# A change to a kernel

A Trainium2 kernel in raw Bass. Each change is traced through the code before it is run; then its result is given, and at the end why.

## The inputs

From the reference program:

~~~python
kernel_name = 'mk_metaformer_d1_conv_nchw128_r4_4e395d'
_drawn_inputs = setup_inputs
def setup_inputs(seed: int=0):
    np.random.seed(seed)
    _w = jnp.asarray
    def _rec_inputs():
        import jax
        import jax.numpy as jnp
        _gk = jax.random.key(seed)
        x = -7.109e-05 + 0.9999 * jax.random.normal(jax.random.fold_in(_gk, 1), (8, 32, 64, 64), jnp.float32)
        return x
    x = _rec_inputs()
    def _L0_conv_setup():
        import jax, jax.numpy as jnp
        import numpy as np
        HEADS = 4
        WS = 8
        EPS = 1e-06
        key = jax.random.key(seed)
        k1, k2, k3 = jax.random.split(key, 3)
        B, C, H, W = (8, 32, 64, 64)
        x = jax.random.normal(k1, (B, C, H, W), dtype=jnp.float32)
        norm_w = jnp.ones((C,), dtype=jnp.float32)
        norm_b = jnp.zeros((C,), dtype=jnp.float32)
        qkv_w = jax.random.normal(k2, (3 * C, C), dtype=jnp.float32) * C ** (-0.5)
        qkv_b = jnp.zeros((3 * C,), dtype=jnp.float32)
        proj_w = jax.random.normal(k3, (C, C), dtype=jnp.float32) * C ** (-0.5)
        proj_b = jnp.zeros((C,), dtype=jnp.float32)
        return {'x': x, 'norm_w': norm_w, 'norm_b': norm_b, 'qkv_w': qkv_w, 'qkv_b': qkv_b, 'proj_w': proj_w, 'proj_b': proj_b}
    _L0_conv_all = _L0_conv_setup()
    _L0_conv_in = {k: v for k, v in _L0_conv_all.items() if k in ('norm_w', 'norm_b', 'qkv_w', 'qkv_b', 'proj_w', 'proj_b')}
    del _L0_conv_all
    def _L0_ffn_setup():
        import jax, jax.numpy as jnp
        import numpy as np
        B, N, D, C, E, K = (8, 2048, 32, 32, 8, 2)
        key = jax.random.key(seed)
        k0, k1, k2 = jax.random.split(key, 3)
        x = jax.random.normal(k0, (B, N, D), dtype=jnp.float32)
        router_w = jax.random.normal(k1, (D, E), dtype=jnp.float32) * 0.05
        router_b = jnp.zeros((E,), dtype=jnp.float32)
        expert_w = jax.random.normal(k2, (E, D, C), dtype=jnp.float32) * (1.0 / np.sqrt(D))
        expert_b = jnp.zeros((E, C), dtype=jnp.float32)
        return {'x': x, 'router_w': router_w, 'router_b': router_b, 'expert_w': expert_w, 'expert_b': expert_b}
    _L0_ffn_all = _L0_ffn_setup()
    _L0_ffn_in = {k: v for k, v in _L0_ffn_all.items() if k in ('router_w', 'router_b', 'expert_w', 'expert_b')}
    del _L0_ffn_all
    return {'x': x, 'L0_conv_norm_w': _L0_conv_in['norm_w'], 'L0_conv_norm_b': _L0_conv_in['norm_b'], 'L0_conv_qkv_w': _L0_conv_in['qkv_w'], 'L0_conv_qkv_b': _L0_conv_in['qkv_b'], 'L0_conv_proj_w': _L0_conv_in['proj_w'], 'L0_conv_proj_b': _L0_conv_in['proj_b'], 'L0_ffn_router_w': _L0_ffn_in['router_w'], 'L0_ffn_router_b': _L0_ffn_in['router_b'], 'L0_ffn_expert_w': _L0_ffn_in['expert_w'], 'L0_ffn_expert_b': _L0_ffn_in['expert_b']}
def setup_inputs(seed=0):
    import zlib
    import numpy as np
    out = dict(_drawn_inputs(seed))
    spreads = {'L0_conv_norm_w': (1.0, 0.2),
     'L0_conv_norm_b': (0.0, 0.1),
     'L0_conv_qkv_b': (0.0, 0.1),
     'L0_conv_proj_b': (0.0, 0.1),
     'L0_ffn_router_b': (0.0, 0.1),
     'L0_ffn_expert_b': (0.0, 0.1)}
    factors = {}
    for name, (base, spread) in spreads.items():
        noise = np.random.default_rng([zlib.crc32(name.encode()), seed]).standard_normal(out[name].shape)
        drawn = base * np.exp(spread * noise) if base else spread * noise
        out[name] = jnp.asarray(drawn.astype(out[name].dtype))
    for name, factor in factors.items():
        out[name] = (out[name] * factor).astype(out[name].dtype)
    return out
~~~

## The kernel

This version passes the check below. Parts that the changes do not touch are left out, as marked.

~~~python
from contextlib import ExitStack
import concourse.bass as bass
from concourse import mybir
B, C, H, W = 8, 32, 64, 64
HEADS, WS, E = 4, 8, 8
D = C // HEADS
TOK = WS * WS
NW = W // WS
P = 128
IMG = P // C
GROUPS = B // IMG
CHUNK = WS * W
BANDS = H // WS
CHUNKS = GROUPS * BANDS
QUAD = 4
QUADS = CHUNKS // QUAD
PAIRS = IMG // 2
HALVES = HEADS // 2
SPLITS = 3
SCALE = float(D) ** -0.5
EPS_CONV, EPS_FFN, EPS_INST = 1e-6, 1e-5, 1e-6
WEIGHTS = (("c_centre", (P,)), ("c_mean", (C,)), ("c_spread", (QUAD, P)), ("c_eps", (3,)),
# ... lines 23 to 26 left out
FAR = -3.0e38
F32 = mybir.dt.float32
BF16 = mybir.dt.bfloat16
ALU = mybir.AluOpType
ACT = mybir.ActivationFunctionType
AX = mybir.AxisListType
def metaformer_block(nc, io):
    x_v = io["x"].rearrange("(g b) c y x -> g (b c) (y x)", b=IMG)
    out_v = io["out"].rearrange("(g b) c (n y) x -> (b c) g n (y x)", b=IMG, y=WS)
    with ExitStack() as ctx:
        def sb(name, shape, dt=F32):
            return ctx.enter_context(nc.sbuf_tensor(name, shape, dt))
        def sem(name):
            return ctx.enter_context(nc.semaphore(name))
        stage = sb("stage", [P, CHUNKS * CHUNK])
        x_win = sb("x_win", [P, CHUNKS * CHUNK])
        act_all = sb("act_all", [P, CHUNKS * CHUNK])
# ... lines 44 to 47 left out
        t_norm = x_win
# ... lines 49 to 51 left out
        out_sb = sb("out_sb", [P, 2, CHUNK])
# ... lines 53 to 78 left out
        const, at = {}, 0
# ... lines 80 to 91 left out
        bank = [ctx.enter_context(nc.psum_tensor(f"bank{i}", [P, 512], F32)) for i in range(8)]
# ... lines 93 to 98 left out
        def norm_sems(tag):
            return {n: sem(f"{tag}_{n}") for n in
                    ("centred_ps", "squared", "var_ps", "std_ready", "rstd_ready", "rstd_ps", "normed")}
        ln1, ln2 = norm_sems("ln1"), norm_sems("ln2")
# ... lines 103 to 119 left out
        shifted_done = sem("shifted_done")
# ... lines 121 to 128 left out
        x2_done = sem("x2_done")
        logits_ps = sem("logits_ps")
        gate_step = sem("gate_step")
# ... lines 132 to 135 left out
        scaled_done = sem("scaled_done")
        y_step = sem("y_step")
        summed = sem("summed")
        stored = sem("stored")
        out_free = sem("out_free")
        XC, NORMED, X2, SH, EXP, OT, SC, Y, SUM, OUT, ONE = 2, 2, 3, 2, 2, 2, 2, 4, 2, 2, 1
        GATE_OPS = 26
        block = ctx.enter_context(nc.Block())
        @block.sync
        def _(sp):
            per = BANDS // QUAD
            for q in range(QUADS):
                sp.dma_start(stage[:, q * QUAD * CHUNK:(q + 1) * QUAD * CHUNK],
                             x_v[q // per, :, (q % per) * QUAD * CHUNK:(q % per + 1) * QUAD * CHUNK]
                             ).then_inc(x_loaded[q], 16)
            def move_gates(ats):
                for j, at in enumerate(ats):
                    for s in range(SPLITS):
                        sp.dma_start(gate_rows[32 * s:32 * s + 32, bass.ds(at, CHUNK)],
                                     gate_parts[32 * j:32 * j + 32, s, :]).then_inc(gates_in[j], 16)
            def repeat_tokens(at, pair):
                for b in range(IMG):
                    for e in range(IMG):
                        sp.dma_start(x_rep[32 * e:32 * e + 32, pair, b, :, :].rearrange("p j n -> p (j n)"),
                                     t_norm[32 * b:32 * b + 32, bass.ds(at, 2 * CHUNK)]).then_inc(x_rep_in[pair], 16)
            first = [j * CHUNK for j in range(QUAD)]
            sp.wait_ge(ln2["normed"], QUAD + NORMED)
            repeat_tokens(first[0], 0)
            repeat_tokens(first[2], 1)
            sp.wait_ge(filled, 4)
            sp.wait_ge(gate_step, GATE_OPS + ONE)
            move_gates(first)
            with sp.Fori(0, QUADS - 1) as q:
                used0 = sp.snap(q * QUAD + (2 + SUM))
                split, used1 = sp.snap(q * GATE_OPS + (2 * GATE_OPS + ONE)), sp.snap(q * QUAD + (4 + SUM))
                ats = [sp.snap(q * (QUAD * CHUNK) + (QUAD + j) * CHUNK) for j in range(QUAD)]
                sp.wait_ge(summed, used0)
                repeat_tokens(ats[0], 0)
                sp.wait_ge(gate_step, split)
                move_gates(ats)
                sp.wait_ge(summed, used1)
                repeat_tokens(ats[2], 1)
        @block.gpsimd
        def _(pool):
            pool.sem_inc(out_free, OUT)
            pool.memset(v_flat, 0.0).then_inc(filled, 1)
            pool.wait_ge(filled, 1)
            for b in range(2):
                pool.memset(v_cols[b * 64:b * 64 + 64, :, :, b, 1, :].rearrange("p u g d -> p (u g) d"),
                            1.0).then_inc(filled, 1)
                pool.wait_ge(filled, 2 + b)
            for q in range(QUADS):
                pool.wait_ge(x_loaded[q], 16)
                with pool.Fori(q * QUAD, (q + 1) * QUAD) as c:
                    pool.tensor_copy(
                        x_win[:, bass.ds(c * CHUNK, CHUNK)].rearrange("p (win y x) -> p win y x", win=NW, y=WS),
                        stage[:, bass.ds(c * CHUNK, CHUNK)].rearrange("p (y win x) -> p win y x", win=NW, y=WS),
                    ).then_inc(x_win_ready, 1)
            pool.memset(gate_rows[:, :], 0.0).then_inc(filled, 1)
            with pool.Fori(0, QUADS // 2) as i:
                for u in range(2):
                    for j in range(QUAD):
                        c = i * (2 * QUAD) + (u * QUAD + j)
                        pool.wait_ge(summed, c + 1 + SUM)
                        pool.dma_start(out_v[:, bass.ds(i, 1), u * QUAD + j, :].rearrange("p a n -> p (a n)"),
                                       out_sb[:, j % 2, :]).then_inc(stored, 16)
                        pool.wait_ge(stored, c * 16 + 16)
                        pool.sem_inc(out_free, 1)
        def cols(half):
            return slice(0, CHUNK) if half is None else slice(half * CHUNK // 2, (half + 1) * CHUNK // 2)
        def centre(pe, sems, quad, j, source, half=None):
            c = quad * QUAD + j
            if half != 1:
                pe.wait_ge(sems["squared"], c + 1)
            one = nc.tensor.matmul(bank[j % 2][:, cols(half)], const["c_centre"][:, :], source(c, half),
                                   start=True, stop=True)
            if half != 0:
                one.then_inc(sems["centred_ps"], 1)
        def variances(pe, sems, quad, at=2):
            pe.wait_ge(sems["std_ready"], quad + ONE)
            pe.wait_ge(sems["squared"], quad * QUAD + (QUAD + XC))
            for j in range(QUAD):
                last = nc.tensor.matmul(bank[at][32 * j:32 * j + 32, :], const["c_mean"][:, :], squares[:, j, :],
                                        start=True, stop=True)
            last.then_inc(sems["var_ps"], 1)
        def spread(pe, sems, quad, j, banks, half=None):
            c = quad * QUAD + j
            if j == 0:
                pe.wait_ge(sems["rstd_ready"], quad + (1 + ONE))
            if half != 1:
                pe.wait_ge(sems["normed"], c + (1 + NORMED - len(banks)))
            one = nc.tensor.matmul(bank[banks[j % len(banks)]][:, cols(half)], const["c_spread"][:, j, :],
                                   rstd[:, cols(half)], start=True, stop=True)
            if half != 0:
                one.then_inc(sems["rstd_ps"], 1)
        def square(act, sems, quad, j, target):
            c = quad * QUAD + j
            act.wait_ge(sems["centred_ps"], c + 1)
            nc.scalar.activation(target[:, bass.ds(c * CHUNK, CHUNK)], bank[j % 2][:, :], ACT.Copy)
            if j == 0:
                act.wait_ge(sems["var_ps"], quad + ONE)
            nc.scalar.activation(squares[:, j, :], bank[j % 2][:, :], ACT.Square).then_inc(sems["squared"], 1)
        def deviations(act, sems, quad, eps, at=2):
            act.wait_ge(sems["var_ps"], quad + (1 + ONE))
            act.wait_ge(sems["rstd_ready"], quad + ONE)
            nc.scalar.activation(std[:, :], bank[at][:, :], ACT.Sqrt, bias=eps).then_inc(sems["std_ready"], 1)
        def reciprocals(dve, sems, quad):
            dve.wait_ge(sems["std_ready"], quad + (1 + ONE))
            dve.wait_ge(sems["rstd_ps"], quad * QUAD + ONE)
            nc.vector.reciprocal(rstd[:, :], std[:, :]).then_inc(sems["rstd_ready"], 1)
        def normalise(dve, sems, quad, j, target, banks):
            c = quad * QUAD + j
            at = bass.ds(c * CHUNK, CHUNK)
            dve.wait_ge(sems["rstd_ps"], c + (1 + ONE))
            nc.vector.tensor_tensor(target[:, at], target[:, at], bank[banks[j % len(banks)]][:, :],
                                    ALU.mult).then_inc(sems["normed"], 1)
        LN1_BANKS, LN2_BANKS, LN2_FIRST = (3, 4), (3, 0, 1), (3, 1, 2)
        @block.tensor
        def _(pe):
            for s, k in ((proj_ps, ONE), (ln1["var_ps"], ONE), (ln2["var_ps"], ONE),
                         (ln1["rstd_ps"], ONE), (ln2["rstd_ps"], ONE)):
                pe.sem_inc(s, k)
            pe.sem_inc(y_step, Y)
            def natural(c, half):
                return stage[:, bass.ds(c * CHUNK, CHUNK)].rearrange("p (y win x) -> p win y x", win=NW, y=WS)
            pe.wait_ge(first_loaded, 16)
            for q in range(2):
                pe.wait_ge(x_loaded[q], 16)
                for j in range(QUAD):
                    centre(pe, ln1, q, j, natural)
                variances(pe, ln1, q)
            for q in range(2, QUADS):
                pe.wait_ge(x_loaded[q], 16)
            with pe.Fori(0, QUADS - 2) as q:
                for j in range(QUAD):
                    spread(pe, ln1, q, j, LN1_BANKS)
                    centre(pe, ln1, q + 2, j, natural)
                variances(pe, ln1, q + 2)
            pe.wait_ge(weights_loaded, 16)
            nc.tensor.matmul(bank[7][:, 0:1], const["c_wp"][:, :], const["c_vb"][:, :],
                             start=True, stop=True).then_inc(bias_ps, 1)
            def queries(m):
                pe.wait_ge(x_cur_ready, m + 1)
                pe.wait_ge(x2_done, m + 1)
                nc.tensor.matmul(bank[0][:, :], const["c_wq"][:, :], x_cur[:, :],
                                 start=True, stop=True).then_inc(q_ps, 1)
            def keys(m):
                pe.wait_ge(q_done, m + 1)
                nc.tensor.matmul(bank[0][:, :], const["c_wk"][:, :], x_cur[:, :],
                                 start=True, stop=True).then_inc(k_ps, 1)
            def values(m, first=False):
                if not first:
                    pe.wait_ge(v_done, m * 2)
                for w in range(NW):
                    for hl in range(2):
                        last = nc.tensor.matmul(bank[1][64 * hl:64 * hl + 64, w * 64:w * 64 + 64],
                                                x_cur[:, w * TOK:w * TOK + TOK], const["c_wv"][:, hl, :],
                                                start=True, stop=True)
                last.then_inc(v_ps, 1)
            def score(m, u, w):
                if w == 0:
                    pe.wait_ge(q_masks, m + 1)
                    pe.wait_ge(k_masks, m + 1)
                pe.wait_ge(shifted_done, m * NW + (w + 1))
                for p in range(PAIRS):
                    last = nc.tensor.matmul(bank[2 + w % 2][:, p * 256:p * 256 + 256],
                                            q_img[:, u, w, 2 * p:2 * p + 2, :].rearrange("p b t -> p (b t)"),
                                            k_head[:, u, :, w * TOK:w * TOK + TOK], start=True, stop=True)
                last.then_inc(score_ps, 1)
            def turn(n, w):
                pe.wait_ge(shifted_done, n * NW + (w + 1 + SH))
                pe.wait_ge(exp_done, n * NW + (w + 1))
                for k in range(PAIRS * HALVES):
                    last = nc.tensor.transpose(bank[4 + w % 2][:, k * P:k * P + P],
                                               shifted[:, w % 4, k * P:k * P + P], const["c_ident"][:, :])
                last.then_inc(turned_ps, 1)
            def weigh(n, u, w):
                if w == 0:
                    pe.wait_ge(v_done, n * 2 + 2)
                if w % 4 == 0:
                    pe.wait_ge(o_turned, n * 2 + (w // 4 + 1))
                pe.wait_ge(exp_done, n * NW + (w + 1 + EXP))
                for b in range(IMG):
                    for hh in range(HALVES):
                        at, k = hh * 256 + (w % 4) * TOK, (b // 2) * HALVES + hh
                        last = nc.tensor.matmul(
                            bank[6 + w // 4][32 * b:32 * b + 32, at:at + TOK],
                            v_cols[:, u, (w * IMG + b) * HALVES + hh, :, :, :].rearrange("p b n d -> p (b n d)"),
                            probs[:, w % 4, k * P + (b % 2) * TOK:k * P + (b % 2) * TOK + TOK],
                            start=True, stop=True)
                last.then_inc(pv_ps, 1)
            def project(n, k_waits):
                pe.wait_ge(o_back, n * 2 + 2)
                pe.wait_ge(k_done, k_waits)
                nc.tensor.matmul(bank[0][:, :], const["c_wp"][:, :], o_chan[:, :],
                                 start=True, stop=True).then_inc(proj_ps, 1)
            def tokens(c, half):
                at = cols(half)
                return act_all[:, bass.ds(c * CHUNK + at.start, at.stop - at.start)]
            def chunk(m, u, first=False, final=False):
                for w in range(NW):
                    score(m, u, w)
                    if not final:
                        if w == 1:
                            queries(m + 1)
                        if w == 2:
                            keys(m + 1)
                    if w >= 2:
                        turn(m, w - 2)
                    elif not first:
                        turn(m - 1, w - 2 + NW)
                    if w >= 3:
                        weigh(m, u, w - 3)
                    elif not first:
                        weigh(m - 1, 1 - u, w - 3 + NW)
                    if w == 4 and not final:
                        values(m + 1)
                    if final and w == 1:
                        pe.wait_ge(x2_done, CHUNKS - 2 + X2)
                    if final and w == 2:
                        pe.wait_ge(v_done, CHUNKS * 2)
                    if final and 1 <= w < 1 + QUAD:
                        centre(pe, ln2, 0, w - 1, tokens)
                    if final and w == 5:
                        variances(pe, ln2, 0, at=1)
                    if w == 6 and not first:
                        project(m - 1, CHUNKS if final else m + 2)
            for j in range(QUAD):
                spread(pe, ln1, QUADS - 2, j, LN1_BANKS)
            queries(0)
            for j in range(QUAD):
                spread(pe, ln1, QUADS - 1, j, LN1_BANKS)
            keys(0)
            values(0, first=True)
            pe.wait_ge(biases_ready, 1)
            chunk(0, 0, first=True)
            with pe.Fori(0, CHUNKS // 2 - 1) as i:
                chunk(i * 2 + 1, 1)
                chunk(i * 2 + 2, 0)
            chunk(CHUNKS - 1, 1, final=True)
            turn(CHUNKS - 1, NW - 2)
            weigh(CHUNKS - 1, 1, NW - 3)
            turn(CHUNKS - 1, NW - 1)
            weigh(CHUNKS - 1, 1, NW - 2)
            for j in range(3):
                spread(pe, ln2, 0, j, LN2_FIRST)
            weigh(CHUNKS - 1, 1, NW - 1)
            spread(pe, ln2, 0, 3, LN2_FIRST)
            def router(quad, j, half=None):
                if j == 0 and half != 1:
                    pe.wait_ge(ln2["normed"], quad * QUAD + (QUAD + NORMED))
                    pe.wait_ge(ln2["std_ready"], quad + (1 + ONE))
                at = cols(half)
                one = nc.tensor.matmul(bank[2][:, at], const["c_router"][:, j, :],
                                       t_norm[:, bass.ds((quad * QUAD + j) * CHUNK + at.start, at.stop - at.start)],
                                       start=(j == 0), stop=(j == QUAD - 1), skip_group_check=True)
                if j == QUAD - 1 and half != 0:
                    one.then_inc(logits_ps, 1)
            def spread_gates(quad, j, k):
                at = (quad * QUAD + j) * CHUNK
                pe.wait_ge(scaled_done, (quad * QUAD + j) * 8 + (k + 1))
                nc.tensor.matmul(bank[4 + k % 2][:, :], gate_sel[:, k * P:(k + 1) * P], gate_rows[:, bass.ds(at, CHUNK)],
                                 start=True, stop=True).then_inc(gate_ps, 1)
            def expert(quad, j, k):
                eh, b = k // IMG, k % IMG
                pe.wait_ge(scaled_done, (quad * QUAD + j) * 8 + (k + 1 + SC))
                nc.tensor.matmul(bank[6 + j % 2][32 * b:32 * b + 32, :], const["c_we"][:, eh, :],
                                 scaled[:, k % 4, :], start=False, stop=(eh == 1),
                                 skip_group_check=True).then_inc(y_step, 1)
            def next_norm(quad, at):
                if at < 2 * QUAD:
                    centre(pe, ln2, quad, at // 2, tokens, half=at % 2)
                if at == 9:
                    pe.wait_ge(gate_step, (quad - 1) * GATE_OPS + (1 + ONE))
                    variances(pe, ln2, quad)
                if 0 <= at - 13 < 2 * QUAD:
                    spread(pe, ln2, quad, (at - 13) // 2, LN2_BANKS, half=(at - 13) % 2)
                if 0 <= at - 23 < 2 * QUAD:
                    router(quad, (at - 23) % QUAD, half=(at - 23) // QUAD)
            def mixture(quad, norm_next=False):
                for j in range(QUAD):
                    pe.wait_ge(gates_in[j], quad * (SPLITS * 16) + SPLITS * 16)
                    pe.wait_ge(summed, quad * QUAD + (j + 1))
                    nc.tensor.matmul(bank[6 + j % 2][:, :], const["c_eb"][:, j, :],
                                     gate_f32[:, bass.ds(quad * CHUNK, CHUNK)],
                                     start=True, stop=False, skip_group_check=True)
                    for k in range(2 * IMG):
                        spread_gates(quad, j, k)
                        if k >= 1:
                            expert(quad, j, k - 1)
                        if norm_next:
                            next_norm(quad + 2, j * 2 * IMG + k)
                    expert(quad, j, 2 * IMG - 1)
            for j in range(QUAD):
                router(0, j)
            pe.wait_ge(x2_done, CHUNKS - 1 + X2)
            project(CHUNKS - 1, CHUNKS)
            pe.wait_ge(x2_done, CHUNKS + X2)
            for j in range(QUAD):
                centre(pe, ln2, 1, j, tokens)
            pe.wait_ge(gate_step, 1 + ONE)
            variances(pe, ln2, 1)
            for j in range(QUAD):
                spread(pe, ln2, 1, j, LN2_BANKS)
            for j in range(QUAD):
                router(1, j)
            with pe.Fori(0, QUADS - 2) as q:
                mixture(q, norm_next=True)
            mixture(QUADS - 2)
            mixture(QUADS - 1)
        @block.scalar
        def _(act):
            for sems in (ln1, ln2):
                act.sem_inc(sems["squared"], XC)
                act.sem_inc(sems["std_ready"], ONE)
            act.sem_inc(exp_done, EXP)
            act.dma_start(weights[:, 0:first_cols], io["weights"][:, 0:first_cols]).then_inc(first_loaded, 16)
            act.dma_start(weights[:, first_cols:], io["weights"][:, first_cols:]).then_inc(weights_loaded, 16)
            act.dma_start(gate_in, io["gate_sel"]).then_inc(gate_in_loaded, 16)
            act.wait_ge(first_loaded, 16)
            def first_norm(quad):
                for j in range(QUAD):
                    square(act, ln1, quad, j, act_all)
                deviations(act, ln1, quad, const["c_eps"][:, 0:1])
            first_norm(0)
            first_norm(1)
            with act.Fori(0, QUADS - 2) as q:
                first_norm(q + 2)
            def instance_deviation(g):
                act.wait_ge(inst_step, g * 4 + 1)
                nc.scalar.activation(inst[:, 0, g:g + 1], moments[:, g, 1:2], ACT.Sqrt, bias=const["c_eps"][:, 2:3]
                                     ).then_inc(inst_std, 1)
            def current(m):
                nc.scalar.activation(x_cur[:, :], act_all[:, bass.ds(m * CHUNK, CHUNK)], ACT.Identity,
                                     bias=inst_t[:, bass.ds(m, 1)], scale=inst_s[:, bass.ds(m, 1)]
                                     ).then_inc(x_cur_ready, 1)
            def copy_queries(m):
                act.wait_ge(q_ps, m + 1)
                act.wait_ge(q_masks, m)
                nc.scalar.activation(q_sb[:, :], bank[0][:, :], ACT.Identity, bias=qb_scaled[:, 0:1],
                                     scale=SCALE).then_inc(q_done, 1)
            def copy_keys(m):
                act.wait_ge(k_ps, m + 1)
                act.wait_ge(k_masks, m)
                nc.scalar.activation(k_sb[:, :], bank[0][:, :], ACT.Identity,
                                     bias=const["c_kb"][:, 0:1]).then_inc(k_done, 1)
            def mask_queries(m, u, b):
                if b == 0:
                    act.wait_ge(q_done, m + 1)
                one = nc.scalar.activation(q_img[:, u, :, b, :], q_sb[:, :].rearrange("p (win t) -> p win t", win=NW),
                                           ACT.Copy, scale=const["c_masks"][:, b:b + 1])
                if b == IMG - 1:
                    one.then_inc(q_masks, 1)
            def mask_keys(m, u, h):
                if h == 0:
                    act.wait_ge(k_done, m + 1)
                one = nc.scalar.activation(k_head[:, u, h, :], k_sb[:, :], ACT.Copy,
                                           scale=const["c_masks"][:, IMG + h:IMG + h + 1])
                if h == HEADS - 1:
                    one.then_inc(k_masks, 1)
            def copy_values(m, u):
                act.wait_ge(v_ps, m + 1)
                for hl in range(2):
                    nc.scalar.activation(v_cols[64 * hl:64 * hl + 64, u, :, hl, 0, :],
                                         bank[1][64 * hl:64 * hl + 64, :].rearrange("p (g d) -> p g d", d=D),
                                         ACT.Copy).then_inc(v_done, 1)
            def exps(n, w):
                act.wait_ge(turned_ps, n * NW + (w + 1))
                nc.scalar.activation(probs[:, w % 4, :], bank[4 + w % 2][:, :], ACT.Exp).then_inc(exp_done, 1)
            def chunk(m, u, first=False, final=False):
                for w in range(NW):
                    if w >= 2:
                        exps(m, w - 2)
                    elif not first:
                        exps(m - 1, w - 2 + NW)
                    if not final:
                        if w == 0:
                            current(m + 1)
                        if w == 1:
                            copy_queries(m + 1)
                        if w == 2:
                            copy_keys(m + 1)
                        for k in range(2):
                            if w in (3, 4):
                                mask_queries(m + 1, 1 - u, 2 * (w - 3) + k)
                            if w in (5, 6):
                                mask_keys(m + 1, 1 - u, 2 * (w - 5) + k)
                        if w == 7:
                            copy_values(m + 1, 1 - u)
                    if final and 1 <= w < 1 + QUAD:
                        square(act, ln2, 0, w - 1, t_norm)
                    if final and w == 6:
                        deviations(act, ln2, 0, const["c_eps"][:, 1:2], at=1)
            instance_deviation(0)
            act.wait_ge(affine_ready, 1)
            current(0)
            copy_queries(0)
            act.wait_ge(x_win_ready, CHUNKS)
            for b in range(IMG):
                mask_queries(0, 0, b)
            copy_keys(0)
            for h in range(HEADS):
                mask_keys(0, 0, h)
            act.wait_ge(filled, 3)
            copy_values(0, 0)
            instance_deviation(1)
            chunk(0, 0, first=True)
            with act.Fori(0, CHUNKS // 2 - 1) as i:
                chunk(i * 2 + 1, 1)
                chunk(i * 2 + 2, 0)
            chunk(CHUNKS - 1, 1, final=True)
            exps(CHUNKS - 1, NW - 2)
            exps(CHUNKS - 1, NW - 1)
            def layer_norm(quad):
                for j in range(QUAD):
                    square(act, ln2, quad, j, t_norm)
                deviations(act, ln2, quad, const["c_eps"][:, 1:2])
            def gate_exps(quad):
                act.wait_ge(gate_step, quad * GATE_OPS + (10 + ONE))
                nc.scalar.activation(small[:, 5, :], small[:, 4, :], ACT.Exp).then_inc(gate_exp, 1)
            layer_norm(1)
            gate_exps(0)
            with act.Fori(0, QUADS - 2) as q:
                layer_norm(q + 2)
                gate_exps(q + 1)
            gate_exps(QUADS - 1)
        @block.vector
        def _(dve):
            for s, k in ((ln1["normed"], NORMED), (ln2["normed"], NORMED), (x2_done, X2), (o_turned, OT),
                         (shifted_done, SH), (scaled_done, SC), (summed, SUM), (gate_step, ONE),
                         (ln1["rstd_ready"], ONE), (ln2["rstd_ready"], ONE)):
                dve.sem_inc(s, k)
            def statistics(quad):
                for j in range(QUAD):
                    c = quad * QUAD + j
                    dve.wait_ge(ln1["normed"], c + (1 + NORMED))
                    nc.vector.bn_stats(stats[:, bass.ds(c, 1), :].rearrange("p a s -> p (a s)"),
                                       act_all[:, bass.ds(c * CHUNK, CHUNK)]).then_inc(stats_done, 1)
            def instance_norm(g):
                dve.wait_ge(stats_done, (g + 1) * BANDS)
                nc.vector.bn_aggr(moments[:, g, :], stats[:, g * BANDS:(g + 1) * BANDS, :]
                                  .rearrange("p n s -> p (n s)")).then_inc(inst_step, 1)
                dve.wait_ge(inst_std, g + 1)
                nc.vector.reciprocal(inst[:, 1, g:g + 1], inst[:, 0, g:g + 1]).then_inc(inst_step, 1)
                dve.wait_ge(inst_step, g * 4 + 2)
                nc.vector.tensor_scalar(inst[:, 2, g:g + 1], inst[:, 1, g:g + 1], const["c_nw"][:, 0:1], None,
                                        ALU.mult).then_inc(inst_step, 1)
                dve.wait_ge(inst_step, g * 4 + 3)
                nc.vector.tensor_tensor(inst[:, 3, g:g + 1], moments[:, g, 0:1], inst[:, 2, g:g + 1],
                                        ALU.mult).then_inc(inst_step, 1)
                dve.wait_ge(inst_step, g * 4 + 4)
                at = slice(g * BANDS, (g + 1) * BANDS)
                nc.vector.tensor_copy(inst_s[:, at], inst[:, 2, g:g + 1].to_broadcast([P, BANDS]))
                nc.vector.tensor_scalar(inst_t[:, at], inst[:, 3, g:g + 1].to_broadcast([P, BANDS]),
                                        -1.0, const["c_nb"][:, 0:1], ALU.mult, ALU.add).then_inc(affine_ready, 1)
            def first_norm(quad):
                for j in range(QUAD):
                    normalise(dve, ln1, quad, j, act_all, LN1_BANKS)
            reciprocals(dve, ln1, 0)
            with dve.Fori(0, QUADS - 2) as q:
                first_norm(q)
                reciprocals(dve, ln1, q + 1)
                statistics(q)
            dve.wait_ge(weights_loaded, 16)
            nc.vector.tensor_scalar(qb_scaled[:, :], const["c_qb"][:, :], SCALE, None, ALU.mult)
            instance_norm(0)
            first_norm(QUADS - 2)
            reciprocals(dve, ln1, QUADS - 1)
            statistics(QUADS - 2)
            first_norm(QUADS - 1)
            dve.wait_ge(bias_ps, 1)
            nc.vector.tensor_tensor(proj_bias[:, :], bank[7][:, 0:1], const["c_pb"][:, :],
                                    ALU.add).then_inc(biases_ready, 1)
            statistics(QUADS - 1)
            instance_norm(1)
            dve.wait_ge(gate_in_loaded, 16)
            nc.vector.tensor_copy(gate_sel[:, :], gate_in)
            def shift(m, w):
                dve.wait_ge(score_ps, m * NW + (w + 1))
                t = bank[2 + w % 2][:, :].rearrange("p (g k) -> p g k", k=TOK)
                nc.vector.tensor_reduce(neg_max[:, w % 4, :], t, AX.X, ALU.max, negate=True).then_inc(max_done, 1)
                dve.wait_ge(max_done, m * NW + (w + 1))
                nc.vector.tensor_tensor(shifted[:, w % 4, :].rearrange("p (g k) -> p g k", k=TOK), t,
                                        neg_max[:, w % 4, :].unsqueeze(2).to_broadcast([P, PAIRS * HEADS, TOK]),
                                        ALU.add).then_inc(shifted_done, 1)
            def outputs(n, hf):
                dve.wait_ge(pv_ps, n * NW + (4 * hf + 4))
                t = o_tok[:, hf, :, :]
                nc.vector.transpose(t.rearrange("p g c -> p (g c)"), bank[6 + hf][:, :]).then_inc(o_turned, 1)
                dve.wait_ge(o_turned, n * 2 + (hf + 1 + OT))
                nc.vector.reciprocal(o_rden[:, hf, :], t.rearrange("p g (b n d) -> p (g b) n d", b=2, n=2)[:, :, 1, 0]
                                     ).then_inc(o_recip, 1)
                dve.wait_ge(o_recip, n * 2 + (hf + 1))
                for p in range(PAIRS):
                    last = nc.vector.tensor_tensor(
                        o_norm[:, hf, :, p * 16:p * 16 + 16].rearrange("p g (b d) -> p g b d", b=2),
                        t[:, p * 8:p * 8 + 8, :].rearrange("p g (b n d) -> p g b n d", b=2, n=2)[:, :, :, 0, :],
                        o_rden[:, hf, p * 16:p * 16 + 16].rearrange("p (g b) -> p g b", b=2).unsqueeze(3)
                        .to_broadcast([P, 8, 2, D]), ALU.mult)
                last.then_inc(o_normed, 1)
                dve.wait_ge(o_normed, n * 2 + (hf + 1))
                dve.wait_ge(proj_ps, n + ONE)
                nc.vector.transpose(o_chan[:, hf * 256:hf * 256 + 256],
                                    o_norm[:, hf, :, :].rearrange("p g c -> p (g c)")).then_inc(o_back, 1)
            def residual(n):
                dve.wait_ge(proj_ps, n + 1 + ONE)
                at = bass.ds(n * CHUNK, CHUNK)
                nc.vector.scalar_tensor_tensor(out=act_all[:, at], in0=bank[0][:, :], scalar=proj_bias[:, 0:1],
                                               in1=x_win[:, at], op0=ALU.add, op1=ALU.add).then_inc(x2_done, 1)
            def chunk(m, u, first=False, final=False):
                for w in range(NW):
                    shift(m, w)
                    if w == 3 and not first:
                        outputs(m - 1, 1)
                    if w == NW - 1 and not final:
                        if not first:
                            residual(m - 1)
                        outputs(m, 0)
            chunk(0, 0, first=True)
            with dve.Fori(0, CHUNKS // 2 - 1) as i:
                chunk(i * 2 + 1, 1)
                chunk(i * 2 + 2, 0)
            chunk(CHUNKS - 1, 1, final=True)
            reciprocals(dve, ln2, 0)
            residual(CHUNKS - 2)
            for j in range(QUAD):
                normalise(dve, ln2, 0, j, t_norm, LN2_FIRST)
            outputs(CHUNKS - 1, 0)
            outputs(CHUNKS - 1, 1)
            residual(CHUNKS - 1)
            def wide(k):
                return small[:, k, :].unsqueeze(2).to_broadcast([P, CHUNK // E, E])
            def g(t):
                return t.rearrange("p (g e) -> p g e", e=E)
            v = nc.vector
            rank8 = const["c_rank"][:, :].unsqueeze(1).to_broadcast([P, CHUNK // E, E])
            best, second, best_rank, second_rank, gap, e_gap, total, p_best, p_second = range(9)
            def gates(quad, n, first=False):
                if n == 0:
                    dve.wait_ge(logits_ps, quad + 1)
                else:
                    dve.wait_ge(gate_step, quad * GATE_OPS + (n + ONE))
                if n == 0:
                    one = v.tensor_scalar(logit, bank[2][:, :], const["c_rb"][:, 0:1], None, ALU.add)
                elif n == 1:
                    one = v.transpose(logit_t, logit)
# ... lines 682 to 723 left out
                elif n == 22:
                    if not first:
                        for j in range(QUAD):
                            dve.wait_ge(gates_in[j], quad * (SPLITS * 16))
# ... lines 728 to 732 left out
                else:
                    one = v.tensor_tensor(gate_parts[:, 2, :], g_a, gate_parts[:, 1, :], ALU.subtract)
                one.then_inc(gate_step, 1)
            def mixture(quad, gate_next=False, norm_next=False):
                for j in range(QUAD):
                    c = quad * QUAD + j
                    if j % 2 == 0:
                        dve.wait_ge(x_rep_in[j // 2], quad * (IMG * IMG * 16) + IMG * IMG * 16)
                    for k in range(2 * IMG):
                        n = j * 2 * IMG + k
                        dve.wait_ge(gate_ps, c * 8 + (k + 1))
                        dve.wait_ge(y_step, c * 8 + (k + 1))
                        nc.vector.tensor_tensor(scaled[:, k % 4, :], x_rep[:, j // 2, k % IMG, j % 2, :],
                                                bank[4 + k % 2][:, :], ALU.mult).then_inc(scaled_done, 1)
                        if gate_next and n < GATE_OPS:
                            gates(quad + 1, n)
                        if norm_next and n == 11:
                            reciprocals(dve, ln2, quad + 2)
                        if norm_next and n in (15, 17, 19, 21):
                            normalise(dve, ln2, quad + 2, (n - 15) // 2, t_norm, LN2_BANKS)
                    dve.wait_ge(y_step, c * 8 + (8 + Y))
                    dve.wait_ge(out_free, c + 1)
                    nc.vector.tensor_tensor(
                        out_sb[:, j % 2, :].rearrange("p (y win x) -> p win y x", win=NW, y=WS),
                        bank[6 + j % 2][:, :].rearrange("p (win y x) -> p win y x", win=NW, y=WS),
                        act_all[:, bass.ds(c * CHUNK, CHUNK)].rearrange("p (win y x) -> p win y x", win=NW, y=WS),
                        ALU.add).then_inc(summed, 1)
            for n in range(GATE_OPS):
                gates(0, n, first=True)
                if n == 9:
                    reciprocals(dve, ln2, 1)
                if 13 <= n < 13 + QUAD:
                    normalise(dve, ln2, 1, n - 13, t_norm, LN2_BANKS)
            with dve.Fori(0, QUADS - 2) as q:
                mixture(q, gate_next=True, norm_next=True)
            mixture(QUADS - 2, gate_next=True)
            mixture(QUADS - 1)
def _layout(i):
    import numpy as np
    f = np.float32
    eye = np.eye(IMG, dtype=f)
    w = {k[len("L0_"):]: np.asarray(v) for k, v in i.items() if k != "x"}
    qkv = w["conv_qkv_w"].reshape(3, C, C)
    qkv_b = w["conv_qkv_b"].reshape(3, C)
    def per_image(block):
        out = np.zeros((IMG, block.shape[0], IMG, block.shape[1]), f)
        for b in range(IMG):
            out[b, :, b, :] = block
        return out.reshape(IMG * block.shape[0], IMG * block.shape[1])
    def column(v):
        return np.tile(v, IMG).reshape(P, 1)
# ... lines 784 to 790 left out
    spread = np.zeros((QUAD, IMG, E, QUAD, IMG, C), f)
# ... lines 792 to 805 left out
    c = {
# ... lines 807 to 809 left out
        "c_eps": np.tile(np.array([EPS_CONV, EPS_FFN, EPS_INST], f), (P, 1)),
# ... lines 811 to 816 left out
        "c_router": router.reshape(P, QUAD, P), "c_rb": np.tile(w["ffn_router_b"], P // E).reshape(P, 1),
        "c_rank": np.tile(np.arange(E, 0, -1, dtype=f), (P, 1)),
# ... lines 819 to 823 left out
def kernel(**inputs):
# ... lines 825 to 830 left out
    io = {n: nc.dram_tensor(n if n != "x" else "in_x", a.shape, _mybir.dt.from_np(a.dtype), kind="ExternalInput").ap()
          for n, a in arrays.items()}
    io["out"] = nc.dram_tensor("out_0", (B, C, H, W), _mybir.dt.float32, kind="ExternalOutput").ap()
# ... lines 834 to 837 left out
~~~

## The check

Each version is built for the chip and then run in the instruction-level simulator with its race detector on. The run must end, and the outputs must be finite and agree with the reference within bounds. A version can fail by a data race, a semaphore race, a deadlock, NaN or inf, wrong values, a read of memory that it has not written, or a refusal by the build. The simulator fills memory that was never written with NaN and refuses most reads of bytes that still belong to an earlier tile.

## Change 1, to the kernel above

~~~diff
--- before.py
+++ after.py
@@ -249,7 +249,7 @@
             dve.wait_ge(sems["rstd_ps"], c + (1 + ONE))
             nc.vector.tensor_tensor(target[:, at], target[:, at], bank[banks[j % len(banks)]][:, :],
                                     ALU.mult).then_inc(sems["normed"], 1)
-        LN1_BANKS, LN2_BANKS, LN2_FIRST = (3, 4), (3, 0, 1), (3, 1, 2)
+        LN1_BANKS, LN2_BANKS, LN2_FIRST = (3, 4), (3, 0, 1), (1, 3)
         @block.tensor
         def _(pe):
             for s, k in ((proj_ps, ONE), (ln1["var_ps"], ONE), (ln2["var_ps"], ONE),
@@ -350,23 +350,23 @@
                         weigh(m - 1, 1 - u, w - 3 + NW)
                     if w == 4 and not final:
                         values(m + 1)
+                    if final and w == 0:
+                        pe.wait_ge(x2_done, CHUNKS - 2 + X2)
                     if final and w == 1:
-                        pe.wait_ge(x2_done, CHUNKS - 2 + X2)
-                    if final and w == 2:
                         pe.wait_ge(v_done, CHUNKS * 2)
-                    if final and 1 <= w < 1 + QUAD:
-                        centre(pe, ln2, 0, w - 1, tokens)
-                    if final and w == 5:
+                    if final and w < QUAD:
+                        centre(pe, ln2, 0, w, tokens)
+                    if final and w == 4:
                         variances(pe, ln2, 0, at=1)
                     if w == 6 and not first:
                         project(m - 1, CHUNKS if final else m + 2)
             for j in range(QUAD):
                 spread(pe, ln1, QUADS - 2, j, LN1_BANKS)
             queries(0)
-            for j in range(QUAD):
-                spread(pe, ln1, QUADS - 1, j, LN1_BANKS)
             keys(0)
             values(0, first=True)
+            for j in range(QUAD):
+                spread(pe, ln1, QUADS - 1, j, LN1_BANKS)
             pe.wait_ge(biases_ready, 1)
             chunk(0, 0, first=True)
             with pe.Fori(0, CHUNKS // 2 - 1) as i:
@@ -382,8 +382,8 @@
             weigh(CHUNKS - 1, 1, NW - 1)
             spread(pe, ln2, 0, 3, LN2_FIRST)
             def router(quad, j, half=None):
+                pe.wait_ge(ln2["normed"], quad * QUAD + (j + 1 + NORMED))
                 if j == 0 and half != 1:
-                    pe.wait_ge(ln2["normed"], quad * QUAD + (QUAD + NORMED))
                     pe.wait_ge(ln2["std_ready"], quad + (1 + ONE))
                 at = cols(half)
                 one = nc.tensor.matmul(bank[2][:, at], const["c_router"][:, j, :],
@@ -419,6 +419,8 @@
                     nc.tensor.matmul(bank[6 + j % 2][:, :], const["c_eb"][:, j, :],
                                      gate_f32[:, bass.ds(quad * CHUNK, CHUNK)],
                                      start=True, stop=False, skip_group_check=True)
+                    nc.tensor.matmul(bank[6 + j % 2][:, :], const["c_ident"][:, :], tokens(quad * QUAD + j, None),
+                                     start=False, stop=False, skip_group_check=True)
                     for k in range(2 * IMG):
                         spread_gates(quad, j, k)
                         if k >= 1:
@@ -449,6 +451,7 @@
                 act.sem_inc(sems["squared"], XC)
                 act.sem_inc(sems["std_ready"], ONE)
             act.sem_inc(exp_done, EXP)
+            act.sem_inc(summed, SUM)
             act.dma_start(weights[:, 0:first_cols], io["weights"][:, 0:first_cols]).then_inc(first_loaded, 16)
             act.dma_start(weights[:, first_cols:], io["weights"][:, first_cols:]).then_inc(weights_loaded, 16)
             act.dma_start(gate_in, io["gate_sel"]).then_inc(gate_in_loaded, 16)
@@ -522,9 +525,9 @@
                                 mask_keys(m + 1, 1 - u, 2 * (w - 5) + k)
                         if w == 7:
                             copy_values(m + 1, 1 - u)
-                    if final and 1 <= w < 1 + QUAD:
-                        square(act, ln2, 0, w - 1, t_norm)
-                    if final and w == 6:
+                    if final and w < QUAD:
+                        square(act, ln2, 0, w, t_norm)
+                    if final and w == 5:
                         deviations(act, ln2, 0, const["c_eps"][:, 1:2], at=1)
             instance_deviation(0)
             act.wait_ge(affine_ready, 1)
@@ -538,8 +541,8 @@
                 mask_keys(0, 0, h)
             act.wait_ge(filled, 3)
             copy_values(0, 0)
+            chunk(0, 0, first=True)
             instance_deviation(1)
-            chunk(0, 0, first=True)
             with act.Fori(0, CHUNKS // 2 - 1) as i:
                 chunk(i * 2 + 1, 1)
                 chunk(i * 2 + 2, 0)
@@ -553,16 +556,33 @@
             def gate_exps(quad):
                 act.wait_ge(gate_step, quad * GATE_OPS + (10 + ONE))
                 nc.scalar.activation(small[:, 5, :], small[:, 4, :], ACT.Exp).then_inc(gate_exp, 1)
+            def result(quad, j):
+                c = quad * QUAD + j
+                act.wait_ge(y_step, c * 8 + (8 + Y))
+                act.wait_ge(out_free, c + 1)
+                nc.scalar.activation(out_sb[:, j % 2, :].rearrange("p (y win x) -> p win y x", win=NW, y=WS),
+                                     bank[6 + j % 2][:, :].rearrange("p (win y x) -> p win y x", win=NW, y=WS),
+                                     ACT.Copy).then_inc(summed, 1)
             layer_norm(1)
             gate_exps(0)
             with act.Fori(0, QUADS - 2) as q:
-                layer_norm(q + 2)
+                for j in range(QUAD):
+                    square(act, ln2, q + 2, j, t_norm)
+                result(q, 0)
+                deviations(act, ln2, q + 2, const["c_eps"][:, 1:2])
                 gate_exps(q + 1)
+                for j in range(1, QUAD):
+                    result(q, j)
+            result(QUADS - 2, 0)
             gate_exps(QUADS - 1)
+            for j in range(1, QUAD):
+                result(QUADS - 2, j)
+            for j in range(QUAD):
+                result(QUADS - 1, j)
         @block.vector
         def _(dve):
             for s, k in ((ln1["normed"], NORMED), (ln2["normed"], NORMED), (x2_done, X2), (o_turned, OT),
-                         (shifted_done, SH), (scaled_done, SC), (summed, SUM), (gate_step, ONE),
+                         (shifted_done, SH), (scaled_done, SC), (gate_step, ONE),
                          (ln1["rstd_ready"], ONE), (ln2["rstd_ready"], ONE)):
                 dve.sem_inc(s, k)
             def statistics(quad):
@@ -606,8 +626,6 @@
             dve.wait_ge(bias_ps, 1)
             nc.vector.tensor_tensor(proj_bias[:, :], bank[7][:, 0:1], const["c_pb"][:, :],
                                     ALU.add).then_inc(biases_ready, 1)
-            statistics(QUADS - 1)
-            instance_norm(1)
             dve.wait_ge(gate_in_loaded, 16)
             nc.vector.tensor_copy(gate_sel[:, :], gate_in)
             def shift(m, w):
@@ -645,6 +663,8 @@
             def chunk(m, u, first=False, final=False):
                 for w in range(NW):
                     shift(m, w)
+                    if final and w == 6:
+                        reciprocals(dve, ln2, 0)
                     if w == 3 and not first:
                         outputs(m - 1, 1)
                     if w == NW - 1 and not final:
@@ -652,14 +672,15 @@
                             residual(m - 1)
                         outputs(m, 0)
             chunk(0, 0, first=True)
+            statistics(QUADS - 1)
+            instance_norm(1)
             with dve.Fori(0, CHUNKS // 2 - 1) as i:
                 chunk(i * 2 + 1, 1)
                 chunk(i * 2 + 2, 0)
             chunk(CHUNKS - 1, 1, final=True)
-            reciprocals(dve, ln2, 0)
+            for j in range(QUAD):
+                normalise(dve, ln2, 0, j, t_norm, LN2_FIRST)
             residual(CHUNKS - 2)
-            for j in range(QUAD):
-                normalise(dve, ln2, 0, j, t_norm, LN2_FIRST)
             outputs(CHUNKS - 1, 0)
             outputs(CHUNKS - 1, 1)
             residual(CHUNKS - 1)
@@ -750,19 +771,11 @@
                             reciprocals(dve, ln2, quad + 2)
                         if norm_next and n in (15, 17, 19, 21):
                             normalise(dve, ln2, quad + 2, (n - 15) // 2, t_norm, LN2_BANKS)
-                    dve.wait_ge(y_step, c * 8 + (8 + Y))
-                    dve.wait_ge(out_free, c + 1)
-                    nc.vector.tensor_tensor(
-                        out_sb[:, j % 2, :].rearrange("p (y win x) -> p win y x", win=NW, y=WS),
-                        bank[6 + j % 2][:, :].rearrange("p (win y x) -> p win y x", win=NW, y=WS),
-                        act_all[:, bass.ds(c * CHUNK, CHUNK)].rearrange("p (win y x) -> p win y x", win=NW, y=WS),
-                        ALU.add).then_inc(summed, 1)
             for n in range(GATE_OPS):
                 gates(0, n, first=True)
-                if n == 9:
-                    reciprocals(dve, ln2, 1)
-                if 13 <= n < 13 + QUAD:
-                    normalise(dve, ln2, 1, n - 13, t_norm, LN2_BANKS)
+            reciprocals(dve, ln2, 1)
+            for j in range(QUAD):
+                normalise(dve, ln2, 1, j, t_norm, LN2_BANKS)
             with dve.Fori(0, QUADS - 2) as q:
                 mixture(q, gate_next=True, norm_next=True)
             mixture(QUADS - 2, gate_next=True)
~~~

### Trace

1. Hunks in order.
   - `LN2_FIRST` becomes `(1, 3)`.
   - In the final chunk the PE centre, variance and wait lines move one `w` earlier (banks 0, 1).
   - `keys(0)` and `values(0)` move ahead of the last ln1 spreads (banks 0, 1, 3, 4).
   - `router` waits `normed` per `j` (bank 2).
   - `mixture` gains an identity matmul of `tokens` into bank 6/7.
   - The `summed` seed moves to ACT.
   - ACT final squares and deviations move one `w` earlier.
   - `instance_deviation(1)` goes after `chunk(0)`.
   - `result` on ACT replaces the DVE add into `out_sb`.
   - DVE `statistics(QUADS - 1)` and `instance_norm(1)` go after `chunk(0)`.
   - `reciprocals(dve, ln2, 0)` moves to w=6, and the quad 0 normalises go ahead of `residual(CHUNKS - 2)`.
   - Quad 1 reciprocals and normalises go after all of `gates(0, n)`.

2. Spreads with two banks. `spread` waits `normed >= c + (1 + NORMED - 2)`, so j=0..3 wait 1, 2, 3, 4 with seed 2. j=2 reuses bank 1 only after normalise 0, and j=3 reuses bank 3 after normalise 1. Bank 1 held the variances, read by `deviations` before `std_ready`, then `rstd_ready` 2, which j=0 waits for. Bank 3 held score w=7; `turn(CHUNKS - 1, NW - 1)` waits `shifted_done` for w=7 before any spread. Both banks are free.

3. Final chunk, m=15, w=0. Is bank 0 free for centre 0? Its last write is `project(13)`, read by `residual(13)`, which brings `x2_done` to 3+14=17. The wait is `CHUNKS - 2 + X2` = 17. For bank 1 at w=1, `v_done` 32 means `copy_values(15)` finished. Centre 2 waits `squared` 3, so square 0 has read bank 0. Variances at w=4 wait `squared` 6, so bank 1 is read out, and `project(14)` at w=6 is behind that same wait for bank 0.

4. Cycle in that chunk? ACT w=0 runs `exps(14,6)`, then square 0; PE issues turn(14,6), weigh(14,5) and centre 0, and weigh(14,5) needs only exps from chunk 14's w=7. At w=3 ACT runs exps(15,1) and square 3, both fed by PE w=3. PE variances at w=4 therefore complete; ACT w=5 runs exps(15,3), fed by PE w=5, then deviations. DVE reaches `reciprocals` after shift 6; PE score 5 and 6 need only shifts through 3 and 4. DVE `std_ready` 2 arrives. No cycle.

5. Normalises before `residual(14)`. Normalise 0 and 1 need spreads 0 and 1, issued after turn 7. Spread 2 needs normalise 0. Spread 3 follows `weigh(15, 7)`, whose waits are exps 7; its bank's `o_turned` wait was at w=4 and was met by `outputs(14, 1)` in DVE w=3. Then `residual(14)` reads bank 0, and `project(15)` waits `x2_done` 18, exactly `residual(14)`. `repeat_tokens` now can start before `residual(14)`, but it still follows spread 3 and hence the last PE weigh. Allocation lines 44 to 78 are left out; only their aliasing is unseen.

6. ln1 start. `queries(0)` needs `current(0)`, which needs `affine_ready` 1 from `instance_norm(0)`, ahead of `first_norm(2)` on DVE. `keys(0)` waits `q_done` 1 from `copy_queries(0)`. Nothing there needs spreads of quad 3. `reciprocals(ln1, 3)` waits `rstd_ps` 13 = 1+12, the quad 2 spreads already issued. `values(0)` writes bank 1, whose squares were all waited for by `variances`.

7. `instance_norm(1)` after `chunk(0)`. DVE `chunk(0)` ends with `outputs(0, 0)`, needing `pv_ps` 4 from PE w=6. ACT `chunk(0)` needs turns 0..5 and queries, keys, values of chunk 1, all in PE `chunk(0)`. Then `bn_aggr` brings `inst_step` to 5, ACT answers with `inst_std` 2: no circle. No ACT line waits `affine_ready` 2, so is `current(8)` ordered? It sits in ACT `chunk(7)`, after exps of chunk 6, fed by turns, fed by `shifted_done` of shifts queued on DVE after `instance_norm(1)`. The Trainium skill's VectorE and ScalarE queue description gives strict FIFO, so that chain orders the read. `act_all` chunks 12..15 are overwritten only by later residuals.

8. Router waits. Quad 0: 3, 4, 5, 6; j=3 still waits for all four normalises, so the following centre into bank 1 is covered. In `next_norm`, at=23..26 do j=0..3 half 0, at=27..30 half 1; every read chunk has its own wait. The second `start=True` at 27 clears bits after half 0's group is complete, so no partial sum is lost. `std_ready` still guards bank 2.

9. Identity matmul. It follows the `start=True` bias matmul over all 128 partitions and 512 columns, so the bits are set and it adds, as the Trainium skill's PSUM page describes. `tokens(c, None)` gives 512 columns, since `cols(None)` is `slice(0, CHUNK)`. `c_ident` is [P, P], already the transpose identity into F32 banks. `act_all` was completed by `x2_done >= CHUNKS + X2`. Residual plus bias plus experts equals the old sum.

10. `result(q, j)`: `y_step >= c*8 + 12` is seed 4 plus 8(c+1), every expert of chunk c. `out_free >= c + 1` with seed 2 means c-1 stores: slot c-2 is free. PE's next write of that bank, chunk c+2, waits `summed >= c+3`, seed 2 plus c+1 results. ScalarE may read PSUM and write SBUF; the views have three free dimensions, the same element mapping as the removed add.

11. Removed DVE waits. `scaled` slot reuse is still held by `y_step >= c*8 + k + 1`: for c=1, k=0, that is 9, experts 0..4 done, and slot 0 was read by index 4. `x_rep` reuse: SP waits `summed` 4q+4, results through 4q+1, which follow experts that waited `scaled_done`. Does SP read t_norm of quad q+1 too early? Routers of that quad waited `normed` on PE before the experts feeding `y_step`, so it is ordered. All `summed` increments, seed included, are now ACT's.

12. ACT loop, trip q=0: squares of quad 2 need centres at 0..7 within j=0; `result(0,0)` needs expert 7 and no later item. Variances at n=9 need DVE scaled 8 and `gate_step` 28, given by gates(1, 0). DVE may stall at n=14 on the exp; PE n=9 needs no more than scaled 8. Deviations wait `rstd_ready` 3, already given by quad 1. Then gate_exps(1), results 1..3. PE j=1 needs `summed` 2, the seed; j=2 needs result 0; j=3 needs result 1. Trip q=1: j=0 needs `summed` 5, result 2 of quad 0; met. The tail `result(2,0)`, `gate_exps(3)`, results 2 and then 3 counts 16 results, matching pool's 16 stores.

13. Quad 1 reciprocals after 26 gate ops. `gate_exps(0)` is behind `layer_norm(1)`, whose deviations need var_ps 3, from the quad 1 variances behind `gate_step` 2, and `rstd_ready` 2, from quad 0 only. So gates finish first and no circle forms. The middle of `gates` is left out; the visible call sites give it nothing new.

14. No fault was found. The riskiest new access is ACT reading bank 6/7 while PE cycles them; `act.wait_ge(y_step, c * 8 + (8 + Y))` and PE's `summed` wait close it. Next is the unwaited `current(8)`, closed by the shift chain. A pass is forecast, with residual doubt from hidden aliasing.

Verdict before the run: it passes the check (chance of passing: 88 in 100).

### Result

The version passed the check.

## Why change 1 passed

A near version failed with a data race:

~~~text
PsumBankConflict: PSUM bank conflict (core 0): DVE READ(bank2) and the earlier PE WRITE(bank2) both use PSUM bank 2, partitions 0-31, and nothing orders them: the earlier instruction is PE instruction #2158 and engine DVE is only synchronized with PE instructions through #2147.
Prior Instruction I-1428 :  PE Matmult wait:S[ln2_normed]>=4 out=[dt.float32@bank2_set:[[512, 128], [1, 512]]] in=[dt.float32@x_win_set+512:[[8192, 128], [1, 512]], dt.float32@weights_sb_set+1457:[[2426, 128], [1, 128]]] start_tensor_calc=False stop_tensor_calc=False tile_size=(128, 128) tile_position=(0, 0) 
[cut]
~~~

From that version to this one:

~~~diff
--- before.py
+++ after.py
@@ -250,5 +250,5 @@
             nc.vector.tensor_tensor(target[:, at], target[:, at], bank[banks[j % len(banks)]][:, :],
                                     ALU.mult).then_inc(sems["normed"], 1)
-        LN1_BANKS, LN2_BANKS, LN2_FIRST = (3, 4), (3, 0, 1), (1, 3, 2)
+        LN1_BANKS, LN2_BANKS, LN2_FIRST = (3, 4), (3, 0, 1), (1, 3)
         @block.tensor
         def _(pe):
~~~

The weak point is quad 0 of the second norm. `router` now waits `ln2["normed"]` for `quad * QUAD + (j + 1 + NORMED)`, that is 3, 4, 5, 6, instead of 6 before j=0. Routers 0 to 2 may therefore write `bank[2]` while later normalises are pending.

In the near version `LN2_FIRST` is `(1, 3, 2)`, so `spread` j=2 writes bank 2 and `normalise` j=2 reads it. The PE write in the message waits `S[ln2_normed]>=4` and reads `x_win_set+512`, so it is `router(0, 1)`. The seed of 2 plus two normalises meets that wait. The message does not name the DVE read, but it is `normalise` j=2: the shifts precede `normalise` 0, which the router's wait covers, and `gates(0, 0)` waits `logits_ps` behind all four routers, so no other DVE read of bank 2 is left unordered. Its `rstd_ps` wait orders it after its spread, not against the router. The router could also overwrite the spread values before they are read.

Here `LN2_FIRST = (1, 3)`: no quad 0 normalise reads bank 2. Earlier bank 2 reads, the final chunk's even shifts, precede normalise 0 on the DVE's FIFO queue, and router 0 waits for that normalise. The original kernel had bank 2 in the tuple, but router 0 waited for all four normalises.

The rule, from the PSUM skill page and the message: two engines must be ordered on one bank and quadrant, even when each data read has its wait. Chip timing is not run.

The trace in hindsight. The forecast was right. Steps 2 and 8 decide it only together: step 2 places the spreads in banks 1 and 3, step 8 recounts the router waits 3, 4, 5, 6. Neither asks whether a router write meets a pending normalise read.

Step 8 is false for quad 0 in "`std_ready` still guards bank 2": its `deviations` call uses `at=1`, so that wait shows bank 1 was read. Bank 2 is protected there by the two-bank tuple and by the normalise behind the last shifts.

The run met no failure in the moved statistics, the ACT results or the identity matmul. Steps 5 and 13 left aliasing and the middle of `gates` unseen; the passing simulator run reports no fault there.

To carry over. When one wait for a whole group is split into a wait per item, check that the consumer's output bank is not an input bank of items still pending, as well as that each item's own data is ready.
